# A change to a kernel

A Trainium2 kernel in Tile. Each change is traced through the code before it is run; then its result is given, and at the end why.

## The inputs

From the reference program:

~~~python
kernel_name = 'mk_hybrid_d1_jaxref_r4_895a68'
~~~

The reference program's inputs, by name, type and shape:

~~~text
L0_attn_a_x: float32 [2, 2048, 256]
L0_attn_a_wq: float32 [256, 256]
L0_attn_a_wk: float32 [256, 256]
L0_attn_a_wv: float32 [256, 256]
L0_attn_a_wo: float32 [256, 256]
L0_attn_b_Wqk: float32 [256, 512]
L0_attn_b_bqk: float32 [512]
L0_attn_b_Wgate: float32 [256, 16]
L0_attn_b_bgate: float32 [16]
L0_attn_b_Wproj: float32 [256, 256]
L0_attn_b_bproj: float32 [256]
L0_ffn_gate_w: float32 [8, 256]
L0_ffn_w1: float32 [8, 256, 256]
L0_ffn_w2: float32 [8, 256, 256]
~~~

## The kernel

This version passes the check below. Parts that the changes do not touch are left out, as marked.

~~~python
from contextlib import ExitStack
import concourse.bass as bass
import concourse.tile as tile
from concourse import mybir
from concourse._compat import with_exitstack
F32 = mybir.dt.float32
I32 = mybir.dt.int32
BF16 = mybir.dt.bfloat16
AF = mybir.ActivationFunctionType
ALU = mybir.AluOpType
AX = mybir.AxisListType
PSUM = bass.MemoryType.PSUM
DRAM = bass.MemoryType.DRAM
P = 128
# ... lines 15 to 17 left out
GT = 4
# ... lines 19 to 35 left out
NW = 4
# ... lines 37 to 98 left out
def hybrid_kernel(ctx: ExitStack, tc: tile.TileContext, x, wq, wk, wv, wo, wqk, bqk, wgate, bgate, wproj, bproj,
# ... lines 100 to 104 left out
    def constants(pool, place, dtype, queue):
        o, n = at[place]
        t = pool.tile([P, n], dtype, name=f"cst_{place}")
        queue.dma_start(out=t, in_=consts[:, o : o + n])
# ... lines 109 to 112 left out
    def weight(src, name, cols, queue, pool=cpool):
        t = pool.tile([P, NC, cols], F32, name=name)
        queue.dma_start(out=t, in_=src.rearrange("(c p) n -> p c n", p=P))
# ... lines 116 to 148 left out
        for to, n in ((0, C4), (C4, P - C4)):
# ... lines 150 to 195 left out
    def call(of, g, name, *args):
        if g in of:
            getattr(of[g], name)(*args)
# ... lines 199 to 202 left out
    def linear_attention(route):
        with ExitStack() as st:
            one = st.enter_context(tc.tile_pool(name="la_one", bufs=1))
# ... lines 206 to 220 left out
            class Group:
                def __init__(self, g):
                    self.g, self.begun = g, {}
# ... lines 224 to 242 left out
                def feature(self, dst, of):
                    r, e = self.begun.pop(of)
                    nc.vector.scalar_tensor_tensor(dst, e, 1.0, r, ALU.min, ALU.add)
                def keys(self, hf):
# ... lines 247 to 250 left out
                    self.begun["k"] = self.project(wk_sb, hf)
# ... lines 252 to 256 left out
                def queries(self, hf):
                    if hf == 0:
                        self.qT = pool.tile([P, 2, GW], F32, name="qT", tag="qT", bufs=1)
                    self.begun["q"] = self.project(wq_sb, hf)
# ... lines 261 to 310 left out
            class Tile:
# ... lines 312 to 335 left out
                def values(self):
                    own, tok = groups[self.g], self.tok
                    v_ps = mm.tile([P, D], F32, name="v_ps", tag="mm")
                    for c in range(NC):
                        nc.tensor.matmul(v_ps, own.xnT[:, c, tok], wv_sb[:, c, :], start=(c == 0), stop=(c == NC - 1))
                    self.vm = vm = vms[(self.g * GT + self.i) % 3]
                    for par in range(2):
                        to = vm[:, par * D : par * D + D].rearrange("p (q s e) -> p q s e", s=2, e=HD)
                        nc.scalar.copy(to[:, :, par, :],
                                       v_ps.rearrange("p (q s e) -> p q s e", s=2, e=HD)[:, :, par, :])
                    k_ps = mm.tile([P, NC, P], F32, name="kt_ps", tag="mm")
                    for hf in range(2):
                        nc.tensor.transpose(k_ps[:, hf, :], own.kT[:, hf, tok], ident)
                    self.kt = pool.tile([P, NC, P], F32, name="k_tok", tag="k_tok")
                    nc.scalar.copy(self.kt, k_ps)
# ... lines 351 to 389 left out
            def slot(g, i, now, last):
                coming, behind, past = g + 1, g + 2, g - 1
                if now:
                    now.scores()
                if i == 1:
                    call(groups, coming, "key_sums", 1)
                elif i == 2:
                    call(groups, coming, "products", 1)
                elif i == 3:
                    call(groups, coming, "divide")
                if now:
                    now.masks()
                    now.values()
# ... lines 403 to 409 left out
                elif i == 1:
                    call(routes, past - 1, "pairs")
                elif i == 2:
                    call(routes, past - 1, "ranks")
                elif g < NG - 1:
# ... lines 415 to 422 left out
                elif i == 1:
                    call(routes, past, "normalize", range(GT))
                    call(groups, coming, "queries", 0)
                elif i == 2:
                    call(routes, past, "transposes", "ACT")
                    call(groups, coming, "normalizers")
                elif g < NG - 1:
# ... lines 430 to 437 left out
                elif g == NG - 1 and i == 3:
# ... lines 439 to 445 left out
                elif i == 1:
# ... lines 447 to 449 left out
                elif i == 2:
# ... lines 451 to 455 left out
            with tc.manual_schedule(engines=ORDERED):
                warm(mm, zeros, 5)
                own, then = (groups.setdefault(g, Group(g)) for g in range(2))
# ... lines 459 to 470 left out
                then.norm.scale()
# ... lines 472 to 474 left out
                then.normalize(range(GT))
                then.transposes()
# ... lines 477 to 480 left out
                for g in range(NG):
                    for i in range(GT):
                        now = Tile(g, i)
                        slot(g, i, now, last)
                        last = now
# ... lines 486 to 580 left out
    def experts(acc, name, rows, score):
        with ExitStack() as st:
            pool = st.enter_context(tc.tile_pool(name=f"mx_{name}", bufs=2))
            one = st.enter_context(tc.tile_pool(name=f"mo_{name}", bufs=1))
# ... lines 585 to 670 left out
            slot = one.tile([P, 2 * P], I32, name="slot")
            nc.vector.tensor_scalar_add(slot, s_ps.rearrange("p h t -> p (h t)"), -1.0)
            parts_i = one.tile([P, 2, 2 * P], I32, name="parts_i")
            nc.vector.tensor_scalar(parts_i[:, 0, :], slot, 2, None, ALU.arith_shift_right)
            nc.vector.tensor_scalar(parts_i[:, 1, :], slot, GT - 1, None, ALU.bitwise_and)
# ... lines 676 to 784 left out
                            tc.declare_no_dep(add.ins, other.ins, reason="rows of one expert's slots differ")
                        for other in added:
                            tc.add_manual_dep(add.ins, other.ins.name, landed, reason="sums of the expert before")
                        follow(add, reads[-1:])
                        adds.append(add)
                added = adds
                gather((2, 3, 3, 3, 3, 3, 1, 0)[e])
            return added
    def windowed_attention(src, added, route):
        src_t = src[0:N, :].rearrange("(g n p) d -> g p n d", p=P, n=GT)
        with ExitStack() as st:
            one = st.enter_context(tc.tile_pool(name="wa_one", bufs=1))
            pool = st.enter_context(tc.tile_pool(name="wa", bufs=2))
            kpool = st.enter_context(tc.tile_pool(name="wa_k", bufs=2))
            mm = st.enter_context(tc.tile_pool(name="wa_mm", bufs=4, space=PSUM))
            sc = st.enter_context(tc.tile_pool(name="wa_sc", bufs=1, space=PSUM))
            vms = []
            for n in range(3):
                vm = one.tile([P, GT, 2, H4 // 2, 2, HD], F32, name=f"wvm{n}")
                nc.gpsimd.memset(vm, 0.0)
                vms.append(vm)
            cbs = []
            for n in range(2):
                cb = one.tile([P, P], F32, name=f"cb{n}")
                nc.gpsimd.memset(cb[:, 0:R4], 1.0)
                cbs.append(cb)
            bq = one.tile([P, 2], F32, name="bq")
            nc.vector.tensor_scalar(bq, con("parity_q"), bf_sb[:, 0:1], None, ALU.mult)
            class Group:
                def __init__(self, g):
                    self.g, self.first = g, g % BG == 0
                    self.past = groups.get(g - 1)
                def begin(self):
                    self.norm = Norm(pool, xg[self.g])
                def normalize(self, on_scalar=()):
                    self.xn = pool.tile([P, GT, XR], F32, name="wa_xn", tag="xn", bufs=1)
                    self.norm.apply_scalar(self.xn, on_scalar)
                    for i in range(GT):
                        if i not in on_scalar:
                            self.norm.apply(self.xn, i)
                def add_bias(self):
                    nc.gpsimd.tensor_tensor(xg[self.g], xg[self.g], bproj_sb.unsqueeze(1).to_broadcast([P, GT, D]),
                                            ALU.add)
                def transposes(self, copies="ACT"):
                    self.xnT = transposed(pool, mm, self.xn, copies)
                    self.tk = kpool.tile([P, GT, TOK], F32, name="tk", tag="tk")
                    self.own = self.tk[:, :, D4 + C4 : D4 + D]
                def by_token(self, i):
                    ps = mm.tile([P, TOK], F32, name="tk_ps", tag="mm")
                    for c in range(NC):
                        nc.tensor.matmul(ps, self.xnT[:, c, i * P : (i + 1) * P], wt_sb[:, c, :],
                                         start=(c == 0), stop=(c == NC - 1))
                    nc.vector.tensor_tensor(self.tk[:, i, :], ps, bt_sb, ALU.add)
                def by_channel(self, m):
                    ps = mm.tile([P, GW], F32, name="wqk_ps", tag="mm")
                    for c in range(NC):
                        nc.tensor.matmul(ps, wf_sb[:, c, m, :], self.xnT[:, c, :], start=(c == 0), stop=(c == NC - 1))
                    if m == 0:
                        self.qm = pool.tile([P, 2, GW], F32, name="wqm", tag="wqm")
                        for par in range(2):
                            o = at["parity_q"][0] + par
                            nc.scalar.activation(self.qm[:, par, :], ps, AF.Identity, bias=bq[:, par : par + 1],
                                                 scale=cst[:, o : o + 1])
                    else:
                        nc.scalar.activation(self.kT[:, PAD : PAD + GW], ps, AF.Identity, bias=bf_sb[:, 1:2])
                def keys_before(self):
                    self.kT = kpool.tile([P, PAD + GW], F32, name="wkT", tag="wkT")
                    if self.first:
                        nc.gpsimd.memset(self.kT[:, 0:PAD], 0.0)
                    else:
                        nc.gpsimd.tensor_copy(self.kT[:, 0:PAD], self.past.kT[:, GW : GW + PAD])
                def shifts(self, a=0, z=GT, third=nc.sync):
                    own, past = self.own, self.past
                    if a == 0:
                        self.ks = kpool.tile([P, GT, NW - 1, D4], F32, name="ks", tag="ks")
                        if self.first:
                            nc.gpsimd.memset(self.ks[0:32, 0], 0.0)
                    ks = self.ks
                    for w in range(1, NW):
                        queue = third if w == NW - 1 else nc.sync
# ... lines 865 to 871 stand in the diff
                    tk = self.tk
                    vm = vms[self.g % 3]
                    pairs = tk[:, :, D4 : D4 + C4].rearrange("p i (q s e) -> p i q s e", s=2, e=HD)
                    for par in range(2):
                        nc.gpsimd.tensor_copy(vm[:, :, par, :, par, :], pairs[:, :, :, par, :])
                    self.vb = vb = kpool.tile([P, GT, 2, H4 // 2, 2, HD], F32, name="wvb", tag="wvb")
                    nc.sync.dma_start(out=vb[64:P], in_=vm[0:64])
                    nc.sync.dma_start(out=vb[0:64, 1:GT], in_=vm[64:P, 0 : GT - 1])
                    if self.first:
                        nc.gpsimd.memset(vb[0:64, 0], 0.0)
                    else:
                        nc.sync.dma_start(out=vb[0:64, 0], in_=vms[(self.g - 1) % 3][64:P, GT - 1])
                def gates_begin(self, a=0, z=GT):
                    if a == 0:
                        self.gl = pool.tile([P, GT, H], F32, name="gl", tag="gl")
                    gl, n = self.gl[:, a:z], z - a
                    gm = pool.tile([P, GT], F32, name="gm", tag="gm")[:, a:z]
                    logits = self.tk[:, a:z, D4 + D : TOK]
                    nc.vector.reduce_max(gm, logits, axis=AX.X)
                    nc.vector.tensor_tensor(gl, logits, gm.unsqueeze(2).to_broadcast([P, n, H]), ALU.subtract)
                    nc.scalar.activation(gl, gl, AF.Exp)
                def gates_end(self, a=0, z=GT):
                    gl, n = self.gl[:, a:z], z - a
                    gs = pool.tile([P, GT], F32, name="gs", tag="gs")[:, a:z]
                    nc.vector.reduce_sum(gs, gl, axis=AX.X)
                    nc.vector.reciprocal(gs, gs)
                    nc.vector.tensor_tensor(gl, gl, gs.unsqueeze(2).to_broadcast([P, n, H]), ALU.mult)
                def multiply(self, i, engine=nc.gpsimd):
                    if i == 0:
                        self.s4 = pool.tile([P, GT, NW, NH4], F32, name="s4", tag="s4")
                        self.prs = {}
                    self.prs[i] = pr = pool.tile([P, NW, D4], F32, name="pr4", tag="pr4", bufs=4)
                    q = self.tk[:, i, 0:D4]
                    engine.tensor_tensor(pr[:, 0, :], q, self.own[:, i, :], ALU.mult)
                    engine.tensor_tensor(pr[:, 1:NW, :], q.unsqueeze(1).to_broadcast([P, NW - 1, D4]), self.ks[:, i],
                                         ALU.mult)
                def sum_scores(self, i):
                    nc.vector.reduce_sum(self.s4[:, i].rearrange("p w h -> p (w h)"),
                                         self.prs[i].rearrange("p w (h d) -> p (w h) d", d=HD), axis=AX.X)
                def softmax_begin(self, a=0, z=GT):
                    s4, n = self.s4[:, a:z], z - a
                    if a == 0:
                        if self.first:
                            s4e = s4[:, 0, 1:NW, :].rearrange("p w h -> p (w h)")
                            nc.vector.tensor_tensor(s4e, s4e, con("shift"), ALU.add)
                        self.m4 = pool.tile([P, GT, NH4], F32, name="m4", tag="m4")
                    m4 = self.m4[:, a:z]
                    nc.vector.reduce_max(m4, s4.rearrange("p i w h -> p i h w"), axis=AX.X)
                    nc.vector.tensor_tensor(s4, s4, m4.unsqueeze(2).to_broadcast([P, n, NW, NH4]), ALU.subtract)
                    nc.scalar.activation(s4, s4, AF.Exp, scale=0.25)
                def softmax_end(self, a=0, z=GT):
                    s4, m4, n = self.s4[:, a:z], self.m4[:, a:z], z - a
                    nc.vector.reduce_sum(m4, s4.rearrange("p i w h -> p i h w"), axis=AX.X)
                    nc.vector.reciprocal(m4, m4)
                    nc.vector.tensor_tensor(m4, m4, self.gl[:, a:z, H4:H], ALU.mult)
                    nc.vector.tensor_tensor(s4, s4, m4.unsqueeze(2).to_broadcast([P, n, NW, NH4]), ALU.mult)
                    if a == 0:
                        self.og = pool.tile([P, GT, D4], F32, name="og", tag="og")
                        self.pvs = {}
                def weigh_values(self, i, engine=nc.gpsimd):
                    s4 = self.s4
                    self.pvs[i] = pv = pool.tile([P, D4, NW], F32, name="pv4", tag="pr4", bufs=4)
                    engine.tensor_tensor(pv[:, :, 0].rearrange("p (h d) -> p h d", d=HD),
                                         s4[:, i, 0, :].unsqueeze(2).to_broadcast([P, NH4, HD]),
                                         self.own[:, i, :].rearrange("p (h d) -> p h d", d=HD), ALU.mult)
                    engine.tensor_tensor(
                        pv[:, :, 1:NW].rearrange("p (h d) w -> p w h d", d=HD),
                        s4[:, i, 1:NW, :].unsqueeze(3).to_broadcast([P, NW - 1, NH4, HD]),
                        self.ks[:, i].rearrange("p w (h d) -> p w h d", d=HD), ALU.mult)
                def sum_values(self, i):
                    nc.vector.reduce_sum(self.og[:, i, :], self.pvs[i], axis=AX.X)
            class Tile:
                def __init__(self, g, i):
                    self.g, self.i, self.t = g, i, (g % BG) * GT + i
                    self.pts = {}
                def scores(self):
                    i, t = self.i, self.t
                    kT, qm = groups[self.g].kT, groups[self.g].qm
                    tok = slice(i * P, (i + 1) * P)
                    k0 = PAD + i * P
# ... lines 952 to 1014 left out
                    c_ps = mm.tile([P, 2, P], F32, name="c_ps", tag="mm")
                    nc.tensor.transpose(c_ps[:, 0, :], og[:, self.i, 0:P], ident)
                    nc.tensor.transpose(c_ps[:, 1, :], self.cb, ident)
                    self.cT = pool.tile([P, 2, P], F32, name="cT", tag="cT")
                    nc.scalar.copy(self.cT, c_ps)
                def values(self):
                    g, i, t, pts = self.g, self.i, self.t, self.pts
                    vb = groups[g].vb
                    def va(back):
                        n = g * GT + i - back
                        return vms[n // GT % 3][:, n % GT]
                    o_ps = mm.tile([P, P], F32, name="wo_ps", tag="mm")
                    nc.tensor.transpose(o_ps[0:R4, :], groups[g].og[:, i, P:D4], ident)
                    def weigh(pair, par, v, p, q, start):
                        nc.tensor.matmul(o_ps[R4 + 32 * pair : R4 + 32 * pair + 32, q],
                                         v[:, par, pair].rearrange("p s e -> p (s e)"), p, start=start, stop=True,
                                         skip_group_check=True)
                    everyone = slice(0, P)
                    far = [(0, 2 - n, pts[0][:, n, :]) for n in range(3) if t >= 2 - n]
                    far += [(1, 1 - n, pts[1][:, n, :]) for n in range(2) if t >= 1 - n]
                    near = [(par, half) for par in range(2) for half in range(2)]
                    for k in range(5):
                        if k < len(far):
                            par, back, p = far[k]
                            weigh(0, par, va(back), p, everyone, k == 0)
                        if k < 4:
                            par, half = near[k]
                            q = slice(64 * half, 64 * half + 64)
                            for pair, pt in ((1, pts[1][:, 2 + par, q]), (2, pts[2][:, par, q])):
                                weigh(pair, par, va(0) if half else vb[:, i], pt, q, k == 0)
                    nc.vector.tensor_tensor(self.cT[:, 1, :], o_ps, self.cT[:, 1, :], ALU.mult)
                def project(self):
                    y_ps = mm.tile([P, D], F32, name="pj_ps", tag="mm")
                    for c in range(NC):
                        nc.tensor.matmul(y_ps, self.cT[:, c, :], wproj_sb[:, c, :], start=(c == 0), stop=(c == NC - 1))
                    x = xg[self.g][:, self.i, :]
                    nc.vector.tensor_tensor(x, y_ps, x, ALU.add)
            groups, routes = {}, {}
            tails = []
            end = {}
            def finished(g, i):
                if g < NG - 1:
                    if i == 0:
                        routes[g] = route(g, mm)
                    routes[g].norm.measure(i)
                    done = routes[g] if i == GT - 1 else None
                else:
                    if i == 0:
                        end["xr"] = pool.tile([P, GT, XR], F32, name="xr_end", tag="xn", bufs=1)
                    if i % 2 == 0:
                        tails.append(route(g, mm, i, 2, end["xr"]))
                    tails[-1].norm.measure(i % 2)
                    done = tails[-1] if i % 2 else None
                if done:
                    done.store()
                    done.norm.scale()
            def slot(g, i, now, last, more=None):
                coming, behind, past = g + 1, g + 2, g - 1
                if last:
                    last.transpose(0)
                    last.transpose(1)
                    last.coefficients()
                    if last.g or last.i:
                        call(groups, last.g, "sum_values", last.i)
                begun = g == i == 0
                if i == 0 and g:
                    call(groups, g, "softmax_begin")
                if not begun:
                    now.scores()
                if last:
                    last.transpose(2)
                    last.others()
                if not begun:
                    now.maxima()
                    now.exponentials((2, 3))
                if i == 0:
                    call(groups, coming, "keys_before")
                    if g:
                        call(groups, g, "softmax_end")
                    if coming + 1 < NG:
# ... lines 1095 to 1102 stand in the diff
                    if behind in groups:
                        groups[behind].norm.scale()
                    call(routes, past - 1, "ranks")
                else:
                    call(groups, behind, "normalize")
# ... lines 1108 to 1115 stand in the diff
                    call(groups, coming, "by_channel", i - 2)
                if not begun:
                    now.exponentials((4, 5, 1, 0))
                if last:
                    last.values()
                if i < 2:
                    call(groups, coming, "by_token", 2 * i + 1)
                if i == 0:
                    call(routes, past - 1, "probabilities")
                elif i == 1:
                    call(routes, past, "normalize", range(GT))
                    call(groups, coming, "shifts")
                    call(groups, coming, "values")
                    call(groups, behind, "begin")
                    measure(groups, behind, 0, 1)
                elif i == 2:
                    call(routes, past, "transposes")
                    call(groups, coming, "gates_end")
                    for n in range(GT):
                        call(groups, coming, "multiply", n)
                else:
                    call(routes, past, "logits")
                    call(groups, coming, "sum_scores", 2)
                    call(groups, coming, "sum_scores", 3)
                if last:
                    last.project()
                    finished(last.g, last.i)
                if g == NG - 1 and i == 2:
                    routes[past].logits()
                if i == 0:
                    call(routes, past - 1, "normalized")
                elif i == 3:
                    call(groups, behind, "transposes")
            for g in range(NG):
                for n in ([slice(i, i + 1) for i in range(GT)] if g == 0 else [slice(0, GT)]):
                    load = nc.sync.dma_start(out=xg[g][:, n, :], in_=src_t[g, :, n, :])
                    for add in added:
                        tc.add_manual_dep(load.ins, add.ins.name, landed, reason="sums of the last expert")
            with tc.manual_schedule(engines=ORDERED):
                ready = one.tile([P, 1], F32, name="ready")
                nc.scalar.activation(ready, zeros[:, 0:1], AF.Exp)
                for g in range(2):
                    groups[g] = Group(g)
                    groups[g].begin()
                own, then = groups[0], groups[1]
                measure(groups, 0, *range(GT))
                own.norm.scale()
                warm(mm, xg[0][:, 0, :], 6)
                own.normalize((1, 3))
                own.add_bias()
                measure(groups, 1, 0, 1)
                own.transposes(None)
                own.keys_before()
                measure(groups, 1, 2, 3)
# ... lines 1170 to 1213 stand in the diff
                last.transpose(1)
                last.coefficients()
                own.sum_values(last.i)
                last.transpose(2)
                now.scores()
                last.others()
                now.maxima()
                now.exponentials((2, 3))
                before.probabilities()
                own.sum_values(now.i)
                now.exponentials((4, 5, 1, 0))
                last.values()
                now.transpose(2, nc.vector)
                now.transpose(1, nc.vector)
                last.project()
                now.transpose(0)
                now.coefficients()
                now.others()
                finished(last.g, last.i)
                tails[0].normalize()
                before.normalized()
                now.values()
                before.pairs()
                now.project()
                tails[0].transposes("ACT")
                tails[0].logits()
                finished(now.g, now.i)
                before.ranks()
                tails[0].probabilities()
                tails[1].normalize()
                tails[1].transposes()
                tails[0].normalized()
                tails[0].pairs(nc.vector)
                tails[1].logits()
                tails[1].probabilities()
                tails[0].ranks()
                tails[1].normalized()
                tails[1].pairs(nc.vector)
                tails[1].ranks()
    mid = dpool.tile([NROW, D], F32, name="mid")
    with ExitStack() as st:
        route, rows, score = router(st, mid, "a")
        linear_attention(route)
        added = experts(mid, "a", rows, score)
    with ExitStack() as st:
        route, rows, score = router(st, out, "b")
        windowed_attention(mid, added, route)
        experts(out, "b", rows, score)
def kernel(**inputs):
    import numpy as np
    import concourse.bacc as bacc
    from concourse.bass_utils import run_bass_kernel_spmd
    src = {k: np.asarray(v) for k, v in inputs.items()}
    a = "L0_attn_a_"
    b = "L0_attn_b_"
    consts, at = _constants()
    given = {
        "x": src[a + "x"], "wq": src[a + "wq"], "wk": src[a + "wk"], "wv": src[a + "wv"], "wo": src[a + "wo"],
        "wqk": src[b + "Wqk"], "bqk": src[b + "bqk"], "wgate": src[b + "Wgate"], "bgate": src[b + "bgate"],
        "wproj": src[b + "Wproj"], "bproj": src[b + "bproj"],
        "gate_wt": src["L0_ffn_gate_w"].T, "w1t": src["L0_ffn_w1"].transpose(0, 2, 1),
        "w2t": src["L0_ffn_w2"].transpose(0, 2, 1), "consts": consts,
    }
    nc = bacc.Bacc("TRN2", target_bir_lowering=False, num_devices=1)
    arrays, args = {}, []
    for name, v in given.items():
        v = np.ascontiguousarray(v)
        arrays[f"in_{name}"] = v
        args.append(nc.dram_tensor(f"in_{name}", v.shape, mybir.dt.from_np(v.dtype), kind="ExternalInput").ap())
    out = nc.dram_tensor("out_rows", (NROW, D), F32, kind="ExternalOutput").ap()
    with tile.TileContext(nc) as tc:
        hybrid_kernel(tc, *args, out, at)
    r = run_bass_kernel_spmd(nc, [arrays], core_ids=[0])
    return r.results[0]["out_rows"][0:N].reshape(B, S, D)
~~~

## The check

Each version is built for the chip and then run in the instruction-level simulator with its race detector on. The run must end, and the outputs must be finite and agree with the reference within bounds. A version can fail by a data race, a semaphore race, a deadlock, NaN or inf, wrong values, a read of memory that it has not written, or a refusal by the build. The simulator fills memory that was never written with NaN and refuses most reads of bytes that still belong to an earlier tile. Tile gives a tile its slot at its first write; tiles of one tag take their slots in the order in which the code first writes them, while other ready work may be reordered; a deadlock over slots is found when the kernel is built.

## Change 1, to the kernel above

~~~diff
--- before.py
+++ after.py
@@ -865,7 +865,8 @@
                         queue.dma_start(out=ks[w : w + ROWS, a:z, w - 1, :], in_=own[0:ROWS, a:z])
                         queue.dma_start(out=ks[w + ROWS : P, a:z, w - 1, :], in_=own[ROWS : P - w, a:z])
                         b = max(a, 1)
-                        queue.dma_start(out=ks[0:w, b:z, w - 1, :], in_=own[P - w : P, b - 1 : z - 1])
+                        if b < z:
+                            queue.dma_start(out=ks[0:w, b:z, w - 1, :], in_=own[P - w : P, b - 1 : z - 1])
                         if a == 0 and not self.first:
                             queue.dma_start(out=ks[0:w, 0, w - 1, :], in_=past.own[P - w : P, GT - 1, :])
                 def values(self):
@@ -1095,8 +1096,6 @@
                         groups[behind] = Group(behind)
                 elif i == 1:
                     call(routes, past - 1, "pairs")
-                    if more:
-                        more()
                 elif i == 2:
                     call(groups, coming, "gates_begin")
                     measure(groups, behind, 2, 3)
@@ -1108,8 +1107,11 @@
                     call(groups, behind, "add_bias")
                     call(groups, coming, "sum_scores", 0)
                     call(groups, coming, "sum_scores", 1)
-                for n in (() if begun else (0, 1), (2,), (3,), ())[i]:
-                    call(groups, g, "weigh_values", n)
+                if more:
+                    more(i)
+                else:
+                    for n in ((0, 1), (2,), (3,), ())[i]:
+                        call(groups, g, "weigh_values", n)
                 if i < 2:
                     call(groups, coming, "by_token", 2 * i)
                 else:
@@ -1170,44 +1172,51 @@
                 then.norm.scale()
                 for i in range(2):
                     own.by_token(i)
-                own.shifts(0, 2, nc.gpsimd)
-                for m in range(2):
-                    own.by_channel(m)
+                    own.shifts(i, i + 1, nc.gpsimd)
+                own.gates_begin(0, 2)
+                own.values()
+                own.by_channel(0)
+                own.gates_end(0, 2)
+                own.by_channel(1)
+                own.multiply(0, nc.vector)
                 own.by_token(2)
+                own.sum_scores(0)
                 first = Tile(0, 0)
                 first.scores()
+                own.softmax_begin(0, 1)
                 then.normalize(range(GT))
+                own.softmax_end(0, 1)
                 own.by_token(3)
                 own.shifts(2, GT, nc.gpsimd)
                 then.transposes()
                 first.maxima()
                 first.exponentials((2, 3, 4, 5, 1, 0))
-                own.gates_begin(0, 2)
-                own.values()
-                then.add_bias()
-                own.gates_end(0, 2)
-                for i in range(2):
-                    own.multiply(i, nc.vector)
-                    own.sum_scores(i)
-                own.softmax_begin(0, 2)
-                own.gates_begin(2, GT)
-                own.multiply(2, nc.vector)
-                own.softmax_end(0, 2)
                 own.weigh_values(0, nc.vector)
                 own.sum_values(0)
-                def other_half():
-                    own.sum_scores(2)
-                    own.gates_end(2, GT)
-                    own.multiply(3, nc.vector)
-                    own.sum_scores(3)
-                    own.softmax_begin(2, GT)
-                    own.weigh_values(1, nc.vector)
-                    own.softmax_end(2, GT)
+                own.multiply(1, nc.vector)
+                own.sum_scores(1)
+                def other_tiles(i):
+                    if i == 1:
+                        own.softmax_begin(1, 2)
+                        own.gates_begin(2, GT)
+                        own.multiply(2, nc.vector)
+                        own.softmax_end(1, 2)
+                        own.weigh_values(1, nc.vector)
+                        own.sum_scores(2)
+                    elif i == 2:
+                        own.gates_end(2, GT)
+                        own.multiply(3, nc.vector)
+                        own.sum_scores(3)
+                        own.softmax_begin(2, GT)
+                        then.add_bias()
+                        own.softmax_end(2, GT)
+                        own.weigh_values(2)
+                        own.weigh_values(3)
                 last = None
                 for g in range(NG):
                     for i in range(GT - 1 if g == NG - 1 else GT):
                         now = Tile(g, i) if g or i else first
-                        slot(g, i, now, last, other_half if (g, i) == (0, 1) else None)
+                        slot(g, i, now, last, None if g else other_tiles)
                         last = now
                 now, before, own = Tile(NG - 1, GT - 1), routes[NG - 2], groups[NG - 1]
                 last.transpose(0)
~~~

### Trace

1. The diff in order.
   - `shifts`: the wrap DMA into `ks[0:w, b:z]` is now guarded by `b < z`.
   - `slot`, i == 1: the call `more()` is removed.
   - `slot`, weigh step: `more(i)` replaces the `weigh_values` loop when `more` is given, and the `begun` case goes.
   - Prologue: `shifts` runs per tile (0,1) and (1,2). `own.gates_begin(0, 2)` and `own.values()` move ahead of `by_token(2)` and `by_token(3)`. The softmax of group 0 is split into (0,1), (1,2), (2,4).
   - `other_half` becomes `other_tiles(i)`, which also takes `then.add_bias()` and the weighing of tiles 2 and 3.
   - Loop: `more` is passed on all four slots of g = 0. Among the tags touched are `tk`, `ks`, `gl`, `gm`, `gs`, `s4`, `m4`, `og`, `pr4`, `wvb`, and the `wvm` buffers.

2. The guard. For `shifts(0, 1)`, b = max(0,1) = 1 and z = 1, so the slice is empty and the DMA is skipped. For `shifts(1, 2)`, b = 1 and z = 2, so `ks[0:w, 1:2]` takes `own[P - w : P, 0:1]`, which `by_token(0)` wrote. For `shifts(2, 4)`, b = 2 reads tile 1 and tile 2 of `own`; `by_token` 0 to 3 are all issued by then. The corner `ks[0:w, 0]` of tile 0 is covered by `nc.gpsimd.memset(self.ks[0:32, 0], 0.0)`, since `ks` is made at a == 0 and group 0 is first. In steady state a = 0, z = 4, b = 1, so the guard is always true. Each tile's `ks` is fully written before `multiply(i)` reads it.

3. Gates and softmax, group 0. `gates_begin(0, 2)` makes `gl` and reads `self.tk[:, 0:2, D4 + D : TOK]`, written by `by_token(0)` and `by_token(1)`: `nc.vector.tensor_tensor(self.tk[:, i, :], ps, bt_sb, ALU.add)`. `multiply(0)` makes `s4`, then `sum_scores(0)` fills `s4[:, 0]`. `softmax_begin(0, 1)` applies the shift to tile 0 and makes `m4`. `softmax_end(0, 1)` reads `gl[:, 0:1]`, finished by `gates_end(0, 2)`, and makes `og` and `pvs`. Then `weigh_values(0)` and `sum_values(0)` follow. Nothing is read early here.

4. The rest of the softmax in the slots. In slot (0,1), `softmax_begin(1, 2)` reads `s4[:, 1]`, written by `sum_scores(1)` in the prologue, and `gates_begin(2, GT)` reads `tk` tiles 2 and 3, written by then. `weigh_values(1)` is followed by `sum_values(1)` at the head of slot (0,2), where `last` is tile 1. In slot (0,2), `gates_end(2, GT)`, `multiply(3)`, `sum_scores(3)` come before `softmax_begin(2, GT)`; `sum_scores(2)` came in slot (0,1). `weigh_values(2)` precedes `sum_values(2)` at the head of slot (0,3), and `weigh_values(3)` precedes `sum_values(3)` at slot (1,0). `gm` has three first writes in order (0,2), (2,4), group 1; its first tile was released by the subtract long before the third.

5. Could `pr4` with 4 slots lock up? Order of first writes: multiply 0, weigh 0, multiply 1, multiply 2, weigh 1, multiply 3, weigh 2, weigh 3, then group 1's multiply 0 to 3 in slot (0,2). By the last of slot (0,2), the tiles of multiply 0 to 3 and weigh 0 and 1 have been reduced, leaving weigh 2 and weigh 3 live and two slots free. Group 1's multiply 0 and 1 take those. In slot (0,3) `sum_values(2)` frees one, and `sum_scores(0)` of group 1 frees another, both ahead on the vector queue of `sum_scores` 2 and 3. Slots come from a free pool, so multiply 2 and 3 get theirs. No cycle follows.

6. `then.add_bias()` moved into slot (0,2). It rewrites `xg[1]` in place. Its earlier readers are the measure and normalize of group 1, all in the prologue. `project` of group 1 reads `xg[1]` only after slot (1,0). Group 2 does its own in slot (0,3). The move is harmless.

7. `own.values()` moved. In the passing code it ran after `own.by_token(3)`. Now the order is `by_token(0)`, `shifts(0,1)`, `by_token(1)`, `shifts(1,2)`, `gates_begin(0, 2)`, `values()`, with `by_token(2)` only after `multiply(0, nc.vector)` and `by_token(3)` after `softmax_end(0, 1)`. Does `values` limit itself to tiles 0 and 1? It takes no range: `pairs = tk[:, :, D4 : D4 + C4].rearrange(...)`, and `nc.gpsimd.tensor_copy(vm[:, :, par, :, par, :], pairs[:, :, :, par, :])` runs over all GT = 4 tiles for par 0 and 1.

8. Who wrote `tk[:, 2:4, D4 : D4 + C4]` before that copy? `self.tk` is made in `transposes` with `kpool.tile([P, GT, TOK], F32, ...)`; no memset appears on it. In the printed code the writers are `by_token(i)` alone, one tile each. Only tiles 0 and 1 have been issued. Could the scheduler hold the copy until later? A dependency goes from an earlier write in code order to a later read; here the writes for tiles 2 and 3 are later, so they become writes that wait for the read. The order goes the wrong way, and `manual_schedule` on the ordered engines gives no help.

9. What the bytes hold. The tile is the first `tk` of `wa_k`, so its third and fourth quarter either were never written, and hold NaN, or still belong to a tile of the first half's pools. Either way the GpSimd copy reads bytes of `tk` that no instruction has written for this tile. If it were let through, `vm[:, 2:4]` would carry that data into `wvb` through `vb[64:P] <- vm[0:64]` and into `va(0)` for tiles 2 and 3, and nothing copies `vm` of group 0 again.

10. Remaining place: the non-`more` branch. For g ≥ 1, `(0, 1), (2,), (3,), ()` keeps the old loop; for g = 0, `other_tiles(0)` and `other_tiles(3)` do nothing, and tiles 0 to 3 are weighed once each by prologue and slots. No second fault appears.

11. Weighing. The reordering of softmax, gates, weighing and `pr4` holds. The moved `own.values()` reads tiles 2 and 3 of `tk` ahead of their only writers on every schedule. The forecast is a refused or unwritten read at that copy; NaN downstream is the lesser alternative.

Verdict before the run: it reads memory that it has not written, or goes out of bounds (chance of passing: 3 in 100).

### Result

The version read memory that it had not written, or went out of bounds.

~~~text
RuntimeError: Attempt to read data for sbuf tensor tk_4857 (id: 794) accessed memory that's potentially conflicting with
  - qm_2619 (line 285, id: 431)
  - qm_3022 (line 285, id: 494)
~~~

## Trying a fix

Steps 7 to 9 found this fault: `tk_4857` (id 794) is group 0's `tk`; its unwritten quarters still overlap `qm_2619` (id 431) and `qm_3022` (id 494), line 285. `own.values()` must follow `by_token(3)`; after `first.exponentials` restores the passing order.

~~~diff
--- before.py
+++ after.py
@@ -1175,5 +1175,4 @@
                     own.shifts(i, i + 1, nc.gpsimd)
                 own.gates_begin(0, 2)
-                own.values()
                 own.by_channel(0)
                 own.gates_end(0, 2)
@@ -1192,4 +1191,5 @@
                 first.maxima()
                 first.exponentials((2, 3, 4, 5, 1, 0))
+                own.values()
                 own.weigh_values(0, nc.vector)
                 own.sum_values(0)
~~~

All four `by_token` calls now precede the GpSimd copy, so Tile makes it wait for every quarter of `tk`. `wvb` is still first written before group 1's, and its first reader comes in slot (0, 1). No tile is added. The remaining risk is a fault hidden so far: the new order of `pr4` with 4 slots, or the per-tile shifts. Tracing the queues shows no cycle there, so a pass is likely. Chance of passing: 87 in 100.

The patched version passed the check.

The pass confirms that the early copy was the fault, and that the rest of the change builds and runs with the call moved; the patched version was not run on a chip. The patch cures the fault, giving up the early start of `own.values()`. In the slots, `values` already follows `by_token(3)`, so no second place needs mending.

## Why change 1 failed

Tile orders a read after the writes that stand before it in code order; a writer that stands later can only wait for that read. The check's own rule refuses most reads of bytes that still belong to an earlier tile, this copy's among them. Before the change, the place of `own.values()` after `own.by_token(3)` protected the full-range copy.

Results on a chip would be wrong too (not run): by the code, stale bytes would enter `vm[:, 2:4]` and `vb`, are never replaced for group 0, and feed the weighing matmuls.

The trace in hindsight. The forecast was right. Step 7 decided it, by setting the full-GT copy in `values` against the new places of `by_token(2)` and `by_token(3)`; step 8 closed the escape. Step 9 left two cases open, never-written NaN or an earlier tile's bytes, and the message settles at least part of it in favour of the second. That the earlier tiles come from "the first half's pools" is likely, because the lines that make them are left out. Step 5's order of the eight `pr4` first writes of group 0 is unchanged in the patched version, which passed with the rest of the change in place.

To carry over. When a producer writes a buffer tile by tile and a change pulls a consumer ahead, check which range that consumer reads: it must follow, in code order, the writers of every part it reads, and one that reads the whole buffer must follow the last per-tile writer.
